# A change to a kernel

A Trainium2 kernel in raw Bass. Each change is traced through the code before it is run; then its result is given, and at the end why.

## The inputs

The reference program's inputs, by name, type and shape:

~~~text
x: float32 [16, 128, 512]
ctx_2048: float32 [16, 128, 512]
g_xattn: float32 [2]
g_ffn: float32 [2]
L0_xattn_Wq: float32 [512, 128]
L0_xattn_Wkv: float32 [1024, 128]
L0_xattn_Wout: float32 [128, 512]
L0_xattn_bout: float32 [128]
L0_ffn_gate_w: float32 [8, 512]
L0_ffn_w1: float32 [8, 512, 2048]
L0_ffn_b1: float32 [8, 2048]
L0_ffn_w2: float32 [8, 2048, 512]
L0_ffn_b2: float32 [8, 512]
L1_ffn_gamma: float32 [512]
L1_ffn_beta: float32 [512]
L1_ffn_mu: float32 [512, 16, 128]
L1_ffn_scale: float32 [1]
L1_ffn_W1: float32 [16, 512, 128]
L1_ffn_b1: float32 [16, 128]
L1_ffn_W2: float32 [16, 128, 512]
L1_ffn_b2: float32 [16, 512]
~~~

## The kernel

This version passes the check below. Parts that the changes do not touch are left out, as marked.

~~~python
from contextlib import ExitStack
import numpy as np
import concourse.bass as bass
from concourse import mybir
F32 = mybir.dt.float32
BF16 = mybir.dt.bfloat16
ALU = mybir.AluOpType
ACT = mybir.ActivationFunctionType
AX_X = mybir.AxisListType.X
B, P, N = 16, 128, 512
HEADS = 8
PAIRS = HEADS // 2
TILES = N // P
LN_EPS = 1e-5
def wait(eng, sem, value):
    if not (isinstance(value, int) and value <= 0):
        eng.wait_ge(sem, value)
def batches(eng, body):
    body(0, True, False)
    with eng.Fori(1, B - 1) as b:
# ... lines 21 to 27 left out
    def sb(self, name, shape, dt=F32):
        return self.ctx.enter_context(self.nc.sbuf_tensor(f"{self.stage}_{name}", shape, dt))
    def ps(self, name):
        return self.ctx.enter_context(self.nc.psum_tensor(f"{self.stage}_{name}", [P, N], F32))
    def sem(self, name):
        self.sems.append(self.ctx.enter_context(self.nc.semaphore(f"{self.stage}_{name}")))
        return self.sems[-1]
# ... lines 35 to 43 left out
def batch_of(dram, b):
    return dram[bass.ds(b, 1)].rearrange("a p n -> (a p) n")
def stage_load(nc, x_dram, gates_dram, X, stats, mean_rstd, gates):
    with ExitStack() as ctx:
        m = Memory(nc, ctx, "load")
# ... lines 49 to 54 left out
        def _(sp):
            sp.dma_start(raw_gates[:, :], gates_dram.partition_broadcast(P)).then_inc(gates_loaded, 16)
            for q in range(4):
                sp.dma_start(X[:, 4 * q:4 * q + 4, :],
                             x_dram[4 * q:4 * q + 4].rearrange("b p n -> p b n")).then_inc(x_loaded[q], 16)
# ... lines 60 to 68 left out
    row_statistics(nc, "ln0", X, stats, mean_rstd)
def row_statistics(nc, name, X, stats, mean_rstd):
    with ExitStack() as ctx:
        m = Memory(nc, ctx, name)
        moments = m.sb("moments", [P, B, 2])
# ... lines 74 to 81 left out
        def _(dve):
            for b in range(B):
                nc.vector.bn_stats(stats[:, b, :], X[:, b, :]).then_inc(row_done, 1)
            dve.wait_ge(row_done, B)
            for b in range(B):
                last = nc.vector.bn_aggr(moments[:, b, :], stats[:, b, :])
                last.then_inc(moments_done, 1)
            dve.wait_ge(moments_done, B)
            nc.vector.tensor_scalar(spread[:, :, :], moments[:, :, 1:2], LN_EPS, None, ALU.add).then_inc(eps_added, 1)
            nc.vector.tensor_copy(mean_rstd[:, :, 0:1], moments[:, :, 0:1]).then_inc(rstd_done, 1)
# ... lines 92 to 98 left out
def stage_attention0(nc, wq_dram, wkv_dram, wout_dram, bout_dram, ctx_dram, X, mean_rstd, gates, ident):
# ... lines 100 to 104 left out
    with ExitStack() as ctx:
# ... lines 106 to 138 left out
        hi_done = m.sem("hi_done")
# ... lines 140 to 153 left out
        def wait_tr_out(eng, s, u):
            if u in DVE_TURNS:
                wait(eng, tr_out_dve, s * len(DVE_TURNS) + turns_before(DVE_TURNS, u) + 1)
            else:
                wait(eng, tr_out_act, s * len(ACT_TURNS) + turns_before(ACT_TURNS, u) + 1)
# ... lines 159 to 287 left out
        def _(act):
            def exp(s, p, u):
# ... lines 290 to 294 left out
                nc.scalar.activation(prob[:, p % 2, u // TILES, u % TILES, :], sim[u % 4][:, :], ACT.Exp,
                                     bias=neg_max[:, at:at + 1], scale=-1.0, accum_out=denom[:, at:at + 1])\
                    .then_inc(exp_done, 1)
            def copy_transposes(s, p, u):
# ... lines 299 to 301 left out
                nc.scalar.activation(prob_t[:, p % 2, u // TILES, u % TILES, :], tr[u % 2][:, :], ACT.Copy)\
                    .then_inc(tr_out_act, 1)
            def q_hi(s, p):
                act.wait_ge(q_ready, s + 1)
                nc.scalar.activation(q_nat[p % 2][0][:, :], misc[:, :], ACT.Copy).then_inc(q_hi_out, 1)
            def k_hi(s, p):
                act.wait_ge(k_ready, s + 1)
                nc.scalar.activation(k_nat[p % 2][0][:, :], misc[:, :], ACT.Copy).then_inc(k_hi_out, 1)
            def o_hi(s, p=None):
                act.wait_ge(av_ready, s + 1)
                nc.scalar.activation(o_s[0][:, s % PAIRS if p is None else p, :], av[:, :], ACT.Copy)\
                    .then_inc(o_hi_out, 1)
            def ctx_hi(b):
                act.wait_ge(cx_loaded, 16 * b + 16)
                wait(act, v_ready, PAIRS * b)
                nc.scalar.activation(cx_s[0][:, :], cx[:, :], ACT.Copy).then_inc(cxhi_done, 1)
# ... lines 318 to 348 left out
        def _(dve):
            def less(out, full, hi):
                return nc.vector.tensor_tensor(out, full, hi, ALU.subtract)
            def split_weights(n, width, dst, sign=1.0):
# ... lines 353 to 355 left out
                nc.vector.tensor_scalar(flat[0], src, sign, None, ALU.mult).then_inc(hi_done, 1)
                dve.wait_ge(hi_done, n + 1)
                nc.vector.scalar_tensor_tensor(out=flat[1], in0=src, scalar=sign, in1=flat[0], op0=ALU.mult,
# ... lines 359 to 361 left out
            def normalise_x(b):
                wait(dve, x_lo_done, b)
                nc.vector.tensor_scalar(xn[:, :], x_at(b), mr_at(b, 0), mr_at(b, 1), ALU.subtract, ALU.mult)\
                    .then_inc(xn_done, 1)
            def x_at(b):
                return X[:, bass.ds(b, 1), :].rearrange("p a n -> p (a n)")
# ... lines 368 to 398 left out
            def normalise(s, p, u):
# ... lines 400 to 402 left out
                nc.vector.tensor_scalar(row, row, inv[:, at:at + 1], None, ALU.mult).then_inc(norm_done, 1)
# ... lines 404 to 412 left out
            def bias_x(b):
                wait(dve, x_done, b)
                nc.vector.tensor_scalar(x_biased[:, :], x_at(b), gated_bout[:, 0:1], None, ALU.add).then_inc(xb_done, 1)
            def update_x(b):
                dve.wait_ge(xb_done, b + 1)
                dve.wait_ge(proj_ready, b + 1)
                nc.vector.scalar_tensor_tensor(out=x_at(b), in0=misc[:, :], scalar=gates[:, 0:1], in1=x_biased[:, :],
                                               op0=ALU.mult, op1=ALU.add).then_inc(x_done, 1)
# ... lines 421 to 428 left out
            nc.vector.tensor_scalar(gated_bout[:, :], bout[:, :], gates[:, 0:1], None, ALU.mult).then_inc(w_split, 1)
# ... lines 430 to 483 left out
def stage_route(nc, gate_dram, iota_dram, X, xt, mean_rstd, gates, ident, chosen, route_gain):
    with ExitStack() as ctx:
# ... lines 486 to 505 left out
        loaded = m.sem("loaded")
# ... lines 507 to 513 left out
        def _(sp):
            sp.dma_start(gate_raw[:, :, :], gate_dram).then_inc(loaded, 16)
            sp.dma_start(iota[:, :], iota_dram.partition_broadcast(P)).then_inc(loaded, 16)
# ... lines 517 to 543 left out
        def _(act):
            for b in range(B):
                act.wait_ge(tr_ready, b + 1)
                nc.scalar.activation(xt[0][:, :, b * P:(b + 1) * P], tr[b % 4][:, :].rearrange("p (t n) -> p t n", t=TILES),
                                     ACT.Copy).then_inc(hi_out, 1)
# ... lines 549 to 551 left out
        def _(dve):
# ... lines 553 to 558 left out
            dve.wait_ge(loaded, 32)
# ... lines 560 to 563 left out
            def normalise(b):
                wait(dve, tr_ready, b - 1)
                nc.vector.tensor_scalar(xn[:, b % 2, :], X[:, b, :], mean_rstd[:, b, 0:1], mean_rstd[:, b, 1:2],
                                        ALU.subtract, ALU.mult).then_inc(xn_done, 1)
# ... lines 568 to 576 left out
            nc.vector.tensor_reduce(token_sum[:, :], logits[:, :, :].rearrange("p b e -> p e b"), AX_X, ALU.add)\
# ... lines 578 to 584 left out
            for k in range(TOP_K):
                step(nc.vector.tensor_scalar(onehot[:, k, :], iota[:, :], index_f[:, k:k + 1], None, ALU.is_equal))
                step(nc.vector.tensor_tensor(picked[:, :, :], logits[:, :, :],
                                             onehot[:, k:k + 1, :].to_broadcast([P, B, E]), ALU.mult))
                step(nc.vector.tensor_reduce(pair[:, k, :], picked[:, :, :], AX_X, ALU.add))
# ... lines 590 to 596 left out
            step(nc.vector.tensor_tensor(largest[:, :], pair[:, 0, :], pair[:, 1, :], ALU.add))
            step(nc.vector.reciprocal(inv[:, :], largest[:, :]))
            step(nc.vector.tensor_scalar(inv[:, :], inv[:, :], gates[:, 2:3], None, ALU.mult))
            for c in range(CHUNKS):
                step(nc.vector.tensor_tensor(route_gain[:, c, :], pair[:, c // (CHUNKS // 2), :], inv[:, :], ALU.mult))
def stage_ffn0(nc, w1_dram, b1_dram, w2_dram, b2_dram, X, xt, chosen, route_gain):
    GROUPS = TOKENS // N
    STEP_UNITS = TILES
    with ExitStack() as ctx:
        m = Memory(nc, ctx, "f0")
        raw = [m.sb(f"raw{i}", [P, TILES, N]) for i in range(2)]
        w1 = [[m.sb(f"w1_{x}{i}", [P, TILES, N], BF16) for x in ("hi", "lo")] for i in range(2)]
        w2 = [[m.sb(f"w2_{x}{i}", [P, TILES, N], BF16) for x in ("hi", "lo")] for i in range(2)]
# ... lines 610 to 621 left out
        def chunks(eng, body):
            body(0, 0, False)
            body(1, 1, False)
            with eng.Fori(1, CHUNKS // 2 - 1) as i:
# ... lines 626 to 630 left out
        def _(sp):
# ... lines 632 to 635 left out
            for c in range(CHUNKS):
# ... lines 637 to 641 left out
                sp.dma_start(raw[0][:, :, :], w1_dram[bass.ds(expert[k], 1), :, f * N:(f + 1) * N]
                             .rearrange("a (t p) n -> p (a t) n", p=P)).then_inc(w1_loaded, 16)
                wait(sp, w_split, 2 * c)
                sp.dma_start(raw[1][:, :, :], w2_dram[bass.ds(expert[k], 1), f * N:(f + 1) * N, :]
                             .rearrange("a (t p) n -> p (a t) n", p=P)).then_inc(w2_loaded, 16)
        @block.tensor
        def _(pe):
            def hidden_units(c, parity, g):
                for ft in range(STEP_UNITS):
# ... lines 651 to 654 left out
                    for dt in range(TILES):
                        for i, j in ((0, 0), (0, 1), (1, 0)):
                            last = nc.tensor.matmul(bank, w1[parity][i][:, dt, cols(ft)], xt[j][:, dt, g * N:(g + 1) * N],
                                                    start=(dt, i, j) == (0, 0, 0), stop=(dt, i, j) == (TILES - 1, 1, 0))
                    last.then_inc(h_ready, 1)
            def output_units(c, parity, g):
                pe.wait_ge(h_split, 4 * STEP_UNITS * c + STEP_UNITS * g + STEP_UNITS)
                for nt in range(STEP_UNITS):
# ... lines 663 to 666 left out
                    for ft in range(TILES):
                        for i, j in ((0, 0), (0, 1), (1, 0)):
                            last = nc.tensor.matmul(bank, h[g % 2][i][:, ft, cols(nt)], w2[parity][j][:, ft, :],
# ... lines 670 to 680 left out
        def _(act):
            def split_hi(c, parity):
                for n, (loaded, w) in enumerate(((w1_loaded, w1), (w2_loaded, w2))):
                    act.wait_ge(loaded, 16 * c + 16)
                    if not (isinstance(c, int) and c < 2):
                        wait(act, y_ready, 16 * c - 16)
                    nc.scalar.activation(w[parity][0][:, :, :], raw[n][:, :, :], ACT.Copy).then_inc(w_hi, 1)
# ... lines 688 to 704 left out
        def _(dve):
            def split_lo(c, parity):
                for n, w in enumerate((w1, w2)):
                    dve.wait_ge(w_hi, 2 * c + n + 1)
                    nc.vector.tensor_tensor(w[parity][1][:, :, :], raw[n][:, :, :], w[parity][0][:, :, :],
# ... lines 710 to 712 left out
            for k in range(TOP_K):
                for b in range(B):
                    if k:
                        dve.wait_ge(b2_added, b + 1)
                    nc.vector.scalar_tensor_tensor(out=X[:, b, :], in0=b2[k][:, :],
                                                   scalar=route_gain[:, k * (CHUNKS // 2), b:b + 1], in1=X[:, b, :],
                                                   op0=ALU.mult, op1=ALU.add).then_inc(b2_added, 1)
# ... lines 720 to 730 left out
            def add_output(c, g):
                for nt in range(STEP_UNITS):
# ... lines 733 to 738 left out
                    nc.vector.scalar_tensor_tensor(
                        out=X[:, b, :], in0=y_ps[nt][:, :],
                        scalar=route_gain[:, bass.ds(c, 1), b:b + 1].rearrange("p a n -> p (a n)"),
                        in1=X[:, b, :], op0=ALU.mult, op1=ALU.add).then_inc(y_added, 1)
# ... lines 743 to 770 left out
def stage_unit_heads(nc, ctx_dram, heads_dram, X, mean_rstd, ident, units):
    with ExitStack() as ctx:
# ... lines 773 to 776 left out
        square = m.sb("square", [P, 2, N])
# ... lines 778 to 787 left out
        hi_done, lo_done = m.sem("hi_done"), m.sem("lo_done")
# ... lines 789 to 804 left out
        def wait_source(eng, turn, job):
            b, i = job // 2, job % 2
            if i:
                eng.wait_ge(cx_loaded[b % 2], 16 * (B // 2 * turn + b // 2 + 1))
            else:
                eng.wait_ge(src_done, B * turn + b + 1)
        @block.scalar
        def _(act):
            for job in range(JOBS):
                wait_source(act, 0, job)
                wait(act, sum_ready, job - 1)
                nc.scalar.activation(square[:, job % 2, :], source(0, job), ACT.Square).then_inc(square_done, 1)
            act.wait_ge(norm_done, 2)
            nc.scalar.activation(norm[:, :, :], norm[:, :, :], ACT.Sqrt).then_inc(sqrt_done, 1)
            for job in range(JOBS):
                act.wait_ge(unit_done, job + 1)
                nc.scalar.activation(units[job % 2][0][:, job // 2, :], unit[:, job % 2, :], ACT.Copy).then_inc(hi_done, 1)
        @block.tensor
        def _(pe):
            pe.wait_ge(heads_loaded, 16)
            for job in range(JOBS):
                b, i = job // 2, job % 2
                pe.wait_ge(square_done, job + 1)
                for t in range(TILES):
                    at = (TILES * b + t) * HEADS
                    last = nc.tensor.matmul(sum_ps[i][:, at:at + HEADS], square[:, i, cols(t)], heads[:, :],
# ... lines 831 to 849 left out
        def _(dve):
            def normalise(turn, b):
# ... lines 852 to 856 left out
                nc.vector.tensor_scalar(src[:, b % 2, :], X[:, b, :], mean_rstd[:, b, 0:1], mean_rstd[:, b, 1:2],
                                        ALU.subtract, ALU.mult).then_inc(src_done, 1)
# ... lines 859 to 867 left out
            for job in range(JOBS):
# ... lines 869 to 872 left out
                wait(dve, lo_done, job - 1)
                wait(dve, hi_done, job - 1)
                nc.vector.tensor_tensor(unit[:, job % 2, :], wide_ps[job % 2][:, :], source(1, job), ALU.mult)\
                    .then_inc(unit_done, 1)
                dve.wait_ge(hi_done, job + 1)
                dve.wait_ge(unit_done, job + 1)
                nc.vector.tensor_tensor(units[job % 2][1][:, job // 2, :], unit[:, job % 2, :],
                                        units[job % 2][0][:, job // 2, :], ALU.subtract).then_inc(lo_done, 1)
def stage_attention1(nc, ctx_dram, stack_dram, pick_dram, X, gates, ident, units):
# ... lines 882 to 884 left out
    with ExitStack() as ctx:
# ... lines 886 to 921 left out
        def two_by_two(eng, body):
            body(0, 0, True, False)
            with eng.Fori(0, (B - 2) // 2) as i:
# ... lines 925 to 990 left out
                        if what == "pick":
                            pick_heads(b - 1, t, bank(parity, n, first)).then_inc(misc_ready, 1)
                        else:
                            prepare(b + 1, 1 - parity, what, t, bank(parity, n, first)).then_inc(misc_ready, 1)
            two_by_two(pe, body)
            values(B - 1, 1, 1, TILES - 1)
            for n, (what, t) in enumerate(FINISH):
                pe.wait_ge(misc_out, LAST + n - 1)
                pick_heads(B - 1, t, misc[(LAST + n) % 2]).then_inc(misc_ready, 1)
        @block.scalar
        def _(act):
            def body(b, parity, first, last):
                for st in range(STEPS):
                    for q in range(GROUP):
                        unit = GROUP * (STEPS * b + st) + q
                        act.wait_ge(sim_ready, unit + 1)
                        if q == 0:
                            wait(act, av_ready, STEPS * b + st - 3)
                        nc.scalar.activation(prob[:, st % TILES, q, :], sim[q][:, :], ACT.Exp, scale=ALPHA)\
                            .then_inc(exp_done, 1)
            two_by_two(act, body)
        @block.vector
        def _(dve):
            for i in range(4):
                dve.wait_ge(stack_loaded, 16 * i + 16)
                nc.vector.tensor_copy(stack[:, i, :, :].rearrange("p t n -> p (t n)"), stack_raw[:, :])\
                    .then_inc(stack_done, 1)
            for i in range(2):
                nc.vector.memset(v[i][:, :, :, :], 1.0).then_inc(ones_done, 1)
                nc.vector.memset(q_stack[i][:, :, :], 0.0).then_inc(ones_done, 1)
            dve.wait_ge(ones_done, 4)
            def prepared(parity, what, t, out):
                if what == "k":
                    return nc.vector.tensor_copy(k_stack[parity][:, t, :], out[:, :])
                if what == "q":
                    nc.vector.tensor_copy(q_stack[parity][0:64, 2 * t, :], out[0:64, :]).then_inc(ones_done, 1)
                    return nc.vector.tensor_copy(q_stack[parity][64:128, 2 * t + 1, :], out[64:128, :])
                return nc.vector.tensor_copy(v[parity][:, :, :, 0:D16],
                                             out[:, :].rearrange("p (t h c) -> p t h c", t=TILES, h=HEADS))
            def finished(b, i, out, n):
                if i == 1:
                    nc.vector.reciprocal(inv[:, :], out[:, :]).then_inc(misc_out, 1)
                    return
                dve.wait_ge(misc_out, n)
                nc.vector.tensor_tensor(attended[:, :], out[:, :], inv[:, :], ALU.mult).then_inc(misc_out, 1)
                dve.wait_ge(misc_out, n + 1)
                row = X[:, bass.ds(b, 1), :].rearrange("p a n -> p (a n)")
                nc.vector.scalar_tensor_tensor(out=row, in0=attended[:, :], scalar=gates[:, 1:2], in1=row,
                                               op0=ALU.mult, op1=ALU.add).then_inc(x_done, 1)
            def values_out(b, g):
                dve.wait_ge(av_ready, STEPS * b + TILES * g + TILES)
                nc.vector.tensor_copy(summed[:, g, :], av[g][:, :]).then_inc(av_out, 1)
            for n, (what, t) in enumerate(PREPARE):
                dve.wait_ge(misc_ready, n + 1)
                prepared(0, what, t, misc[n % 2]).then_inc(misc_out, 1)
            def body(b, parity, first, last):
                for st in range(STEPS):
                    if st == 1 and not first:
                        values_out(b - 1, 1)
                    if st == 5:
                        values_out(b, 0)
                    for n, at, what, t in uses(first, last):
                        if at != st:
                            continue
                        dve.wait_ge(misc_ready, use(b, n, first) + 1)
                        if what == "pick":
                            finished(b - 1, t, bank(parity, n, first), use(b, n, first))
                        else:
                            prepared(1 - parity, what, t, bank(parity, n, first)).then_inc(misc_out, 1)
            two_by_two(dve, body)
            values_out(B - 1, 1)
            for n, (what, t) in enumerate(FINISH):
                dve.wait_ge(misc_ready, LAST + n + 1)
                finished(B - 1, t, misc[(LAST + n) % 2], LAST + n)
            dve.wait_ge(x_done, B)
EXPERTS, SLOTS1, HID = 16, 128, 128
ES = EXPERTS * SLOTS1
QUADS = ES // N
def stage_soft_prepare(nc, gamma_dram, beta_dram, scale_dram, mu_dram, w1_dram, w2_dram, X, token_scale, split,
                       x_dram, xln_dram):
# ... lines 1071 to 1077 stand in the diff
        spread = m.sb("spread", [P, B, 1])
# ... lines 1079 to 1096 stand in the diff
            m.sem(x) for x in ("ones_done", "mu_squared", "sum_ready", "mu_clamped"))
        mu_sqrt_done, mu_inv_done, unit_done = m.sem("mu_sqrt_done"), m.sem("mu_inv_done"), m.sem("unit_done")
        block = m.block()
# ... lines 1100 to 1124 stand in the diff
            for c in range(QUADS):
                pe.wait_ge(mu_squared, c + 1)
                wait(pe, mu_clamped, c)
                for t in range(TILES):
                    last = nc.tensor.matmul(sum_ps[:, :], ones[:, :], square[:, t, :], start=t == 0, stop=t == TILES - 1)
                last.then_inc(sum_ready, 1)
# ... lines 1131 to 1145 stand in the diff
                split_hi(W2, c)
                act.wait_ge(unit_done, c + 1)
                split_hi(MU, c)
# ... lines 1149 to 1155 stand in the diff
        @block.gpsimd
# ... lines 1157 to 1167 stand in the diff
        @block.vector
        def _(dve):
            nc.vector.memset(ones[:, :], 1.0).then_inc(ones_done, 1)
            for b in range(B):
                nc.vector.bn_stats(stats[:, b, :], X[:, b, :]).then_inc(row_done, 1)
            dve.wait_ge(row_done, B)
            for b in range(B):
                nc.vector.bn_aggr(moments[:, b, :], stats[:, b, :]).then_inc(moments_done, 1)
            dve.wait_ge(moments_done, B)
            variance = moments[:, :, 1:2]
            nc.vector.tensor_scalar(spread[:, :, :], variance, LN_EPS, None, ALU.add).then_inc(spread_done, 1)
            dve.wait_ge(sqrt_done, 1)
            nc.vector.reciprocal(rstd[:, :, :], spread[:, :, :]).then_inc(small, 1)
            dve.wait_ge(small, 1)
            nc.vector.tensor_tensor(rstd2[:, :, :], variance, rstd[:, :, :], ALU.mult).then_inc(small, 1)
            dve.wait_ge(small, 2)
            nc.vector.tensor_tensor(rstd2[:, :, :], rstd2[:, :, :], rstd[:, :, :], ALU.mult).then_inc(small, 1)
            dve.wait_ge(small, 3)
            nc.vector.tensor_scalar(spread[:, :, :], rstd2[:, :, :], LN_EPS, None, ALU.add).then_inc(spread_done, 1)
            dve.wait_ge(sqrt_done, 2)
            nc.vector.reciprocal(rstd2[:, :, :], spread[:, :, :]).then_inc(small, 1)
# ... lines 1189 to 1200 stand in the diff
                nc.vector.tensor_scalar(mu_length[:, :], sum_ps[:, :], 1e-24, None, ALU.max).then_inc(mu_clamped, 1)
                split_lo(W1, c)
                dve.wait_ge(mu_sqrt_done, c + 1)
# ... lines 1204 to 1213 stand in the diff
            nc.vector.reciprocal(length[:, :], length[:, :]).then_inc(small, 1)
            dve.wait_ge(small, 6)
            dve.wait_ge(loaded, 48)
            nc.vector.tensor_scalar(token_scale[:, :], length[:, :], scale[:, 0:1], None, ALU.mult).then_inc(small, 1)
            dve.wait_ge(small, 7)
def stage_soft(nc, x_dram, xln_dram, b1_dram, b2_dram, out_dram, gates, ident, token_scale, split, X):
    mu, w1, w2 = split
    with ExitStack() as ctx:
        m = Memory(nc, ctx, "so")
        b1 = m.sb("b1", [P, ES])
        b2 = m.sb("b2", [EXPERTS, N])
        x = m.sb("x", [P, N])
        x_out = m.sb("x_out", [P, N])
        xln = m.sb("xln", [P, N])
        xt = [m.sb(f"xt_{i}", [P, TILES, P], BF16) for i in ("hi", "lo")]
        logits, combine, dispatch_flat, hidden = (X[:, QUADS * i:QUADS * i + QUADS, :].rearrange("p q n -> p (q n)")
                                                  for i in range(4))
        dispatch_t = dispatch_flat.rearrange("p (e n) -> p e n", e=EXPERTS)
        xw = [m.sb(f"xw_{i}", [P, ES], BF16) for i in ("hi", "lo")]
        disp = [m.sb(f"disp_{i}", [P, ES], BF16) for i in ("hi", "lo")]
        comb_t = [m.sb(f"comb_t_{i}", [P, ES], BF16) for i in ("hi", "lo")]
        h = [m.sb(f"h_{i}", [P, ES], BF16) for i in ("hi", "lo")]
        g = [m.sb(f"g_{i}", [P, ES], BF16) for i in ("hi", "lo")]
        neg_scale = m.sb("neg_scale", [P, 1])
        neg_row_max = m.sb("neg_row_max", [P, 1])
        row_sum = m.sb("row_sum", [P, 1])
        out_gain = m.sb("out_gain", [P, 2])
        neg_slot_max = m.sb("neg_slot_max", [P, EXPERTS])
        slot_sum = m.sb("slot_sum", [P, EXPERTS])
        slot_inv = m.sb("slot_inv", [P, EXPERTS])
        comb_sum = m.sb("comb_sum", [P, EXPERTS])
        comb_sum_t = m.sb("comb_sum_t", [EXPERTS, P])
        big = [m.ps(f"big{i}") for i in range(2)]
        tr = [m.ps(f"tr{i}") for i in range(2)]
        small = [m.ps(f"small{i}") for i in range(2)]
        x_ps = m.ps("x_ps")
        out_ps = m.ps("out_ps")
        scale_negated = m.sem("scale_negated")
        b_loaded, x_loaded, xln_loaded, stored = m.sem("b_loaded"), m.sem("x_loaded"), m.sem("xln_loaded"), m.sem("stored")
        xt_ready, xt_hi, xt_lo = m.sem("xt_ready"), m.sem("xt_hi"), m.sem("xt_lo")
        logits_ready, logits_out = m.sem("logits_ready"), m.sem("logits_out")
        xw_ready, xw_hi, xw_lo = m.sem("xw_ready"), m.sem("xw_hi"), m.sem("xw_lo")
        row_max, combine_done = m.sem("row_max"), m.sem("combine_done")
        lt_ready, slot_max, dispatch_done, slot_inverted = m.sem("lt_ready"), m.sem("slot_max"), m.sem("dispatch_done"), m.sem("slot_inverted")
        disp_ready, disp_hi, disp_lo = m.sem("disp_ready"), m.sem("disp_hi"), m.sem("disp_lo")
        comb_ready, comb_hi, comb_lo = m.sem("comb_ready"), m.sem("comb_hi"), m.sem("comb_lo")
        comb_summed, comb_sum_ready, comb_sum_out = m.sem("comb_summed"), m.sem("comb_sum_ready"), m.sem("comb_sum_out")
        h_ready, h_biased, gelu_done, h_hi, h_lo = m.sem("h_ready"), m.sem("h_biased"), m.sem("gelu_done"), m.sem("h_hi"), m.sem("h_lo")
        g_ready, g_hi, g_lo = m.sem("g_ready"), m.sem("g_hi"), m.sem("g_lo")
        out_ready, gain_done, out_done = m.sem("out_ready"), m.sem("gain_done"), m.sem("out_done")
        block = m.block()
        def loop(eng, body):
            body(0)
            with eng.Fori(1, B - 1) as b:
                body(b)
        @block.sync
        def _(sp):
            def store(b):
                sp.wait_ge(out_done, b + 1)
                sp.dma_start(batch_of(out_dram, b), x_out[:, :]).then_inc(stored, 16)
            sp.dma_start(b1[:, :], b1_dram.partition_broadcast(P)).then_inc(b_loaded, 16)
            sp.dma_start(b2[:, :], b2_dram).then_inc(b_loaded, 16)
            sp.dma_start(xln[:, :], xln_dram[0]).then_inc(xln_loaded, 16)
            sp.dma_start(x[:, :], x_dram[0]).then_inc(x_loaded, 16)
            sp.wait_ge(xt_ready, 1)
            sp.dma_start(xln[:, :], xln_dram[1]).then_inc(xln_loaded, 16)
            def next_xln(b):
                sp.wait_ge(xt_ready, b + 2)
                sp.dma_start(xln[:, :], batch_of(xln_dram, b + 2)).then_inc(xln_loaded, 16)
            def store_and_next_x(b):
                store(b)
                sp.wait_ge(stored, 16 * b + 16)
                sp.dma_start(x[:, :], batch_of(x_dram, b + 1)).then_inc(x_loaded, 16)
            def body(b):
                next_xln(b)
                store_and_next_x(b)
            body(0)
            with sp.Fori(1, B - 2) as b:
                body(b)
            store_and_next_x(B - 2)
            store(B - 1)
            sp.wait_ge(stored, 16 * B)
        @block.tensor
        def _(pe):
# ... lines 1298 to 1301 left out
            def transpose_x(b):
                pe.wait_ge(xln_loaded, 16 * b + 16)
                wait(pe, comb_sum_out, b - 1)
                for t in range(TILES):
                    last = nc.tensor.transpose(x_ps[:, cols(t)], xln[:, cols(t)], ident[:, :])
# ... lines 1307 to 1312 left out
            def make_logits(b, c):
# ... lines 1314 to 1318 left out
                times(mu, c, big[c % 2][:, :]).then_inc(logits_ready, 1)
            def make_xw(b, c):
# ... lines 1321 to 1324 left out
                times(w1, c, big[c % 2][:, :]).then_inc(xw_ready, 1)
# ... lines 1326 to 1377 left out
            def make_out(b, c):
# ... lines 1379 to 1383 left out
                for e in range(4 * c, 4 * c + 4):
                    last = three(out_ps[:, :], [a[:, cols(e)] for a in g], [w[:, e, :] for w in w2],
                                 start=False, stop=e == EXPERTS - 1)
                if c == QUADS - 1:
# ... lines 1388 to 1390 left out
            for c in range(QUADS):
                make_logits(0, c)
            for c in range(QUADS):
                make_xw(0, c)
            for c in range(QUADS):
# ... lines 1396 to 1432 left out
            for c in range(QUADS):
                transpose_dispatch(B - 1, c)
            for c in range(QUADS):
                transpose_combine(B - 1, c)
            for c in range(QUADS):
                make_h(B - 1, c)
            transpose_sums(B - 1, B)
            for c in range(QUADS):
                make_g(B - 1, c)
            for c in range(QUADS):
                make_out(B - 1, c)
        @block.scalar
        def _(act):
            def hi(ready, count, out, bank, done):
                act.wait_ge(ready, count)
                nc.scalar.activation(out, bank, ACT.Copy).then_inc(done, 1)
# ... lines 1449 to 1451 left out
            def scale_logits(b, c):
# ... lines 1453 to 1457 left out
                nc.scalar.activation(logits[:, cols(c, N)], big[c % 2][:, :], ACT.Copy,
# ... lines 1459 to 1474 left out
            def exp_combine(b):
# ... lines 1476 to 1479 left out
                nc.scalar.activation(combine[:, :], logits[:, :], ACT.Exp, bias=neg_row_max[:, :], scale=-1.0,
                                     accum_out=row_sum[:, :]).then_inc(combine_done, 1)
            def exp_dispatch(b, c):
# ... lines 1483 to 1485 left out
                for i in range(4):
                    e = 4 * c + i
                    nc.scalar.activation(dispatch_t[:, e, :], tr[c % 2][:, cols(i)], ACT.Exp,
                                         bias=neg_slot_max[:, e:e + 1], scale=-1.0,
                                         accum_out=slot_sum[:, e:e + 1]).then_inc(dispatch_done, 1)
            x_hi(0)
            for c in range(QUADS):
                scale_logits(0, c)
            for c in range(QUADS):
                xw_hi_out(0, c)
            exp_combine(0)
            for c in range(QUADS):
# ... lines 1498 to 1530 left out
            for c in range(QUADS):
                disp_hi_out(B - 1, c)
            for c in range(QUADS):
                comb_hi_out(B - 1, c)
            for c in range(QUADS):
                gelu(B - 1, c)
            for c in range(QUADS):
                g_hi_out(B - 1, c)
        @block.vector
        def _(dve):
            def lo(hi_done, count, out, bank, hi, done):
                dve.wait_ge(hi_done, count)
# ... lines 1543 to 1546 left out
            def quad_lo(hi_done, b, c, dst, bank, done):
                lo(hi_done, 4 * b + c + 1, dst[1][:, cols(c, N)], bank[c % 2][:, :], dst[0][:, cols(c, N)], done)
# ... lines 1549 to 1557 left out
            def sum_combine(b):
                dve.wait_ge(combine_done, b + 1)
                wait(dve, comb_sum_ready, b)
                nc.vector.tensor_reduce(comb_sum[:, :], combine[:, :].rearrange("p (e s) -> p e s", e=EXPERTS), AX_X, ALU.add)\
# ... lines 1562 to 1566 left out
            def bias_h(b, c):
# ... lines 1568 to 1575 left out
                for i in range(4):
                    nc.vector.scalar_tensor_tensor(out=hidden[:, cols(e + i)], in0=small[c % 2][:, cols(i)],
                                                   scalar=slot_inv[:, e + i:e + i + 1], in1=b1[:, cols(e + i)],
                                                   op0=ALU.mult, op1=ALU.add).then_inc(h_biased, 1)
# ... lines 1580 to 1584 left out
            def finish(b):
# ... lines 1586 to 1589 left out
                nc.vector.tensor_scalar(out_gain[:, 1:2], out_gain[:, 0:1], gates[:, 3:4], None, ALU.mult)\
                    .then_inc(gain_done, 1)
            def add_out(b):
# ... lines 1593 to 1595 left out
                nc.vector.scalar_tensor_tensor(out=x_out[:, :], in0=out_ps[:, :], scalar=out_gain[:, 1:2], in1=x[:, :],
                                               op0=ALU.mult, op1=ALU.add).then_inc(out_done, 1)
            def negate_scale(b):
                wait(dve, logits_out, 4 * b)
                nc.vector.tensor_scalar(neg_scale[:, :], token_scale[:, bass.ds(b, 1)], -1.0, None, ALU.mult)\
# ... lines 1601 to 1604 left out
            for c in range(QUADS):
                quad_lo(xw_hi, 0, c, xw, big, xw_lo)
            for c in range(QUADS):
                max_of_slots(0, c)
            dve.wait_ge(b_loaded, 32)
            def body(b):
                negate_scale(b + 1)
                x_lo(b + 1)
                for c in range(QUADS):
# ... lines 1614 to 1647 left out
            for c in range(QUADS):
# ... lines 1649 to 1652 left out
            for c in range(QUADS):
                quad_lo(comb_hi, B - 1, c, comb_t, tr, comb_lo)
            for c in range(QUADS):
                bias_h(B - 1, c)
            for c in range(QUADS):
                split_h(B - 1, c)
            sums_out(B - 1)
            for c in range(QUADS):
# ... lines 1661 to 1663 left out
def program(nc, ins, out, stages=9):
    with ExitStack() as ctx:
# ... lines 1666 to 1669 left out
        loaded = m.sem("ident_loaded")
        x_dram = nc.dram_tensor("x_between", (B, P, N), F32, kind="Internal").ap()
        xln_dram = nc.dram_tensor("xln_between", (B, P, N), F32, kind="Internal").ap()
        with nc.Block() as block:
            @block.sync
            def _(sp):
                sp.dma_start(ident[:, :], ins["ident"]).then_inc(loaded, 16)
                sp.wait_ge(loaded, 16)
        with ExitStack() as resident:
            mr = Memory(nc, resident, "resident")
            X = mr.sb("x", [P, B, N])
            stats = mr.sb("stats", [P, B, 6])
            mean_rstd = mr.sb("mean_rstd", [P, B, 2])
            stage_load(nc, ins["x"], ins["gates"], X, stats, mean_rstd, gates)
            if stages >= 1:
                stage_attention0(nc, ins["wq"], ins["wkv"], ins["wout"], ins["bout"], ins["ctx"], X, mean_rstd, gates, ident)
            if stages >= 2:
                with ExitStack() as stage2:
# ... lines 1688 to 1691 left out
                    row_statistics(nc, "ln1", X, stats, mean_rstd)
                    stage_route(nc, ins["gate"], ins["iota"], X, xt, mean_rstd, gates, ident, chosen, route_gain)
                    stage_ffn0(nc, ins["w1"], ins["b1"], ins["w2"], ins["b2"], X, xt, chosen, route_gain)
            if stages >= 3:
                with ExitStack() as stage3:
                    m3 = Memory(nc, stage3, "unit_heads")
                    units = [[m3.sb(f"{t}_{x}", [P, B, N], BF16) for x in ("hi", "lo")] for t in ("q", "k")]
                    row_statistics(nc, "ln2", X, stats, mean_rstd)
                    stage_unit_heads(nc, ins["ctx"], ins["heads"], X, mean_rstd, ident, units)
                    stage_attention1(nc, ins["ctx"], ins["stack"], ins["pick"], X, gates, ident, units)
            if stages < 4:
                stored = m.sem("stored")
                with nc.Block() as block:
                    @block.sync
                    def _(sp):
                        sp.dma_start(out.rearrange("b p n -> p b n"), X[:, :, :]).then_inc(stored, 16)
                        sp.wait_ge(stored, 16)
                return
            m4 = Memory(nc, resident, "soft")
            split = [[m4.sb(f"{t}_{x}", [P, EXPERTS, N], BF16) for x in ("hi", "lo")] for t in ("mu", "w1", "w2")]
            stage_soft_prepare(nc, ins["gamma"], ins["beta"], ins["scale"], ins["mu"], ins["soft_w1"], ins["soft_w2"], X,
                               token_scale, split, x_dram, xln_dram)
            stage_soft(nc, x_dram, xln_dram, ins["soft_b1"], ins["soft_b2"], out, gates, ident, token_scale, split, X)
def pieces(w):
    return np.ascontiguousarray(w.reshape(TILES, P, QUADS, N).transpose(1, 2, 0, 3).reshape(P, QUADS * TILES, N))
def layouts(i):
    a = {k: np.ascontiguousarray(np.asarray(v)) for k, v in i.items()}
    stack, pick, heads = head_selectors()
    return {
# ... lines 1721 to 1727 left out
        "gamma": a["L1_ffn_gamma"][None, :], "beta": a["L1_ffn_beta"][None, :], "scale": a["L1_ffn_scale"][None, :],
        "mu": pieces(a["L1_ffn_mu"].reshape(N, ES)),
# ... lines 1730 to 1734 left out
        "w1": a["L0_ffn_w1"], "w2": a["L0_ffn_w2"], "b2": a["L0_ffn_b2"],
# ... lines 1736 to 1749 left out
~~~

## The check

Each version is built for the chip and then run in the instruction-level simulator with its race detector on. The run must end, and the outputs must be finite and agree with the reference within bounds. A version can fail by a data race, a semaphore race, a deadlock, NaN or inf, wrong values, a read of memory that it has not written, or a refusal by the build. The simulator fills memory that was never written with NaN and refuses most reads of bytes that still belong to an earlier tile.

## Change 1, to the kernel above

~~~diff
--- before.py
+++ after.py
@@ -1071,7 +1071,8 @@
     with ExitStack() as ctx:
         m = Memory(nc, ctx, "sp")
         gamma, beta, scale = m.sb("gamma", [P, N]), m.sb("beta", [P, N]), m.sb("scale", [P, 1])
-        xln = m.sb("xln", [P, B, N])
+        RING = B // 2
+        xln = m.sb("xln", [P, RING, N])
         xln_square = m.sb("xln_square", [P, N])
         stats = m.sb("stats", [P, B, 6])
         moments = m.sb("moments", [P, B, 2])
@@ -1079,18 +1080,19 @@
         rstd = m.sb("rstd", [P, B, 1])
         rstd2 = m.sb("rstd2", [P, B, 1])
         length = m.sb("length", [P, B])
-        raw = [m.sb(f"raw_{x}", [P, TILES, N]) for x in ("mu", "w1", "w2")]
+        raw = [[m.sb(f"raw_{x}", [P, TILES, N]) for x in names] for names in (("mu0", "mu1"), ("w1",), ("w2",))]
         square = m.sb("square", [P, TILES, N])
         ones = m.sb("ones", [P, P])
         mu_length = m.sb("mu_length", [P, N])
         mu_inv = m.sb("mu_inv", [P, N])
         sum_ps = m.ps("sum")
-        loaded, stored = m.sem("loaded"), m.sem("stored")
+        loaded, x_stored = m.sem("loaded"), m.sem("x_stored")
+        stored = [m.sem(f"stored{i}") for i in range(4)]
         row_done, moments_done, small, spread_done, sqrt_done = (
             m.sem(x) for x in ("row_done", "moments_done", "small", "spread_done", "sqrt_done"))
         centred, by_gamma, xln_done, squared, clamped = (
             m.sem(x) for x in ("centred", "by_gamma", "xln_done", "squared", "clamped"))
-        raw_loaded = [m.sem(f"raw_loaded_{x}") for x in ("mu", "w1", "w2")]
+        raw_loaded = [[m.sem(f"raw_loaded_{x}") for x in names] for names in (("mu0", "mu1"), ("w1",), ("w2",))]
         hi_done = [m.sem(f"hi_done_{x}") for x in ("mu", "w1", "w2")]
         lo_done = [m.sem(f"lo_done_{x}") for x in ("mu", "w1", "w2")]
         ones_done, mu_squared, sum_ready, mu_clamped = (
@@ -1100,25 +1102,37 @@
         MU, W1, W2 = range(3)
         def quad(c):
             return slice(TILES * c, TILES * c + TILES)
+        def wait_raw(eng, w, c):
+            eng.wait_ge(raw_loaded[w][c % len(raw[w])], 16 * (c // len(raw[w])) + 16)
+        def buffer(w, c):
+            return raw[w][c % len(raw[w])][:, :, :]
         @block.sync
         def _(sp):
-            for c in range(QUADS):
-                for w, dram in ((MU, mu_dram), (W1, w1_dram), (W2, w2_dram)):
-                    wait(sp, lo_done[w], c)
-                    sp.dma_start(raw[w][:, :, :], dram[:, quad(c), :]).then_inc(raw_loaded[w], 16)
+            def load(w, c):
+                wait(sp, lo_done[w], c - len(raw[w]) + 1)
+                sp.dma_start(buffer(w, c), (mu_dram, w1_dram, w2_dram)[w][:, quad(c), :])\
+                    .then_inc(raw_loaded[w][c % len(raw[w])], 16)
+            load(MU, 0)
+            for c in range(QUADS):
+                load(W1, c)
+                load(W2, c)
+                if c + 1 < QUADS:
+                    load(MU, c + 1)
                 if c == 0:
                     sp.dma_start(gamma[:, :], gamma_dram.partition_broadcast(P)).then_inc(loaded, 16)
                     sp.dma_start(beta[:, :], beta_dram.partition_broadcast(P)).then_inc(loaded, 16)
                     sp.dma_start(scale[:, :], scale_dram.partition_broadcast(P)).then_inc(loaded, 16)
-                    sp.dma_start(x_dram.rearrange("b p n -> p b n"), X[:, :, :]).then_inc(stored, 16)
+                    sp.dma_start(x_dram.rearrange("b p n -> p b n"), X[:, :, :]).then_inc(x_stored, 16)
                 else:
                     for b in range(4 * c - 4, 4 * c):
                         sp.wait_ge(xln_done, b + 1)
-                        sp.dma_start(xln_dram[b], xln[:, b, :]).then_inc(stored, 16)
+                        sp.dma_start(xln_dram[b], xln[:, b % RING, :]).then_inc(stored[b // 4], 16)
             for b in range(B - 4, B):
                 sp.wait_ge(xln_done, b + 1)
-                sp.dma_start(xln_dram[b], xln[:, b, :]).then_inc(stored, 16)
-            sp.wait_ge(stored, 16 * (B + 1))
+                sp.dma_start(xln_dram[b], xln[:, b % RING, :]).then_inc(stored[b // 4], 16)
+            sp.wait_ge(x_stored, 16)
+            for group in stored:
+                sp.wait_ge(group, 64)
         @block.tensor
         def _(pe):
             pe.wait_ge(ones_done, 1)
@@ -1131,15 +1145,15 @@
         @block.scalar
         def _(act):
             def split_hi(w, c):
-                act.wait_ge(raw_loaded[w], 16 * c + 16)
-                nc.scalar.activation(split[w][0][:, quad(c), :], raw[w][:, :, :], ACT.Copy).then_inc(hi_done[w], 1)
+                wait_raw(act, w, c)
+                nc.scalar.activation(split[w][0][:, quad(c), :], buffer(w, c), ACT.Copy).then_inc(hi_done[w], 1)
             for n in range(2):
                 act.wait_ge(spread_done, n + 1)
                 nc.scalar.activation(spread[:, :, :], spread[:, :, :], ACT.Sqrt).then_inc(sqrt_done, 1)
             for c in range(QUADS):
-                act.wait_ge(raw_loaded[MU], 16 * c + 16)
+                wait_raw(act, MU, c)
                 wait(act, sum_ready, c)
-                nc.scalar.activation(square[:, :, :], raw[MU][:, :, :], ACT.Square).then_inc(mu_squared, 1)
+                nc.scalar.activation(square[:, :, :], buffer(MU, c), ACT.Square).then_inc(mu_squared, 1)
                 split_hi(W1, c)
                 act.wait_ge(mu_clamped, c + 1)
                 nc.scalar.activation(mu_length[:, :], mu_length[:, :], ACT.Sqrt).then_inc(mu_sqrt_done, 1)
@@ -1149,7 +1163,7 @@
                 for b in range(4 * c, 4 * c + 4):
                     act.wait_ge(xln_done, b + 1)
                     wait(act, squared, b)
-                    nc.scalar.activation(xln_square[:, :], xln[:, b, :], ACT.Square, accum_out=length[:, b:b + 1])\
+                    nc.scalar.activation(xln_square[:, :], xln[:, b % RING, :], ACT.Square, accum_out=length[:, b:b + 1])\
                         .then_inc(squared, 1)
             act.wait_ge(clamped, 1)
             nc.scalar.activation(length[:, :], length[:, :], ACT.Sqrt).then_inc(sqrt_done, 1)
@@ -1157,11 +1171,11 @@
         def _(pool):
             def plus_beta(b):
                 pool.wait_ge(by_gamma, b + 1)
-                nc.gpsimd.tensor_tensor(xln[:, b, :], xln[:, b, :], beta[:, :], ALU.add).then_inc(xln_done, 1)
+                nc.gpsimd.tensor_tensor(xln[:, b % RING, :], xln[:, b % RING, :], beta[:, :], ALU.add).then_inc(xln_done, 1)
             pool.wait_ge(loaded, 48)
             for b in range(B):
                 pool.wait_ge(centred, b + 1)
-                nc.gpsimd.tensor_tensor(xln[:, b, :], xln[:, b, :], gamma[:, :], ALU.mult).then_inc(by_gamma, 1)
+                nc.gpsimd.tensor_tensor(xln[:, b % RING, :], xln[:, b % RING, :], gamma[:, :], ALU.mult).then_inc(by_gamma, 1)
                 if b:
                     plus_beta(b - 1)
             plus_beta(B - 1)
@@ -1189,12 +1203,17 @@
             dve.wait_ge(small, 4)
             nc.vector.tensor_tensor(rstd[:, :, :], rstd[:, :, :], rstd2[:, :, :], ALU.mult).then_inc(small, 1)
             dve.wait_ge(small, 5)
-            for b in range(B):
-                nc.vector.tensor_scalar(xln[:, b, :], X[:, b, :], moments[:, b, 0:1], rstd[:, b, :],
+            def centre(b):
+                if b >= RING:
+                    dve.wait_ge(stored[(b - RING) // 4], 64)
+                wait(dve, squared, b - RING + 1)
+                nc.vector.tensor_scalar(xln[:, b % RING, :], X[:, b, :], moments[:, b, 0:1], rstd[:, b, :],
                                         ALU.subtract, ALU.mult).then_inc(centred, 1)
+            for b in range(RING):
+                centre(b)
             def split_lo(w, c):
                 dve.wait_ge(hi_done[w], c + 1)
-                nc.vector.tensor_tensor(split[w][1][:, quad(c), :], raw[w][:, :, :], split[w][0][:, quad(c), :],
+                nc.vector.tensor_tensor(split[w][1][:, quad(c), :], buffer(w, c), split[w][0][:, quad(c), :],
                                         ALU.subtract).then_inc(lo_done[w], 1)
             for c in range(QUADS):
                 dve.wait_ge(sum_ready, c + 1)
@@ -1204,10 +1223,14 @@
                 nc.vector.reciprocal(mu_inv[:, :], mu_length[:, :]).then_inc(mu_inv_done, 1)
                 dve.wait_ge(mu_inv_done, c + 1)
                 for t in range(TILES):
-                    last = nc.vector.tensor_tensor(raw[MU][:, t, :], raw[MU][:, t, :], mu_inv[:, :], ALU.mult)
+                    last = nc.vector.tensor_tensor(raw[MU][c % 2][:, t, :], raw[MU][c % 2][:, t, :], mu_inv[:, :],
+                                                   ALU.mult)
                 last.then_inc(unit_done, 1)
                 split_lo(W2, c)
                 split_lo(MU, c)
+                if 0 < c < 3:
+                    for b in range(RING + 4 * c - 4, RING + 4 * c):
+                        centre(b)
             dve.wait_ge(squared, B)
             nc.vector.tensor_scalar(length[:, :], length[:, :], 1e-24, None, ALU.max).then_inc(clamped, 1)
             dve.wait_ge(sqrt_done, 3)
~~~

### Trace

1. Hunks in order.
   - `xln` goes from `[P, B, N]` to `[P, RING, N]`, RING = 8.
   - `raw` becomes a nested list: two buffers for MU, one each for W1 and W2.
   - `stored` splits into `x_stored` and four `stored` semaphores; `raw_loaded` gets one per buffer.
   - `wait_raw` and `buffer` index by `c % len(raw[w])`.
   - SP gets `load(w, c)`, loads MU one quad ahead, stores from slot `b % RING`, and waits on the new semaphores at its end.
   - ACT uses the new names for loads, splits and `xln` squares.
   - Pool uses `b % RING`.
   - DVE gets `centre(b)`: 0..7 up front, 8..11 after c = 1, 12..15 after c = 2. `raw[MU][c % 2]` is normalised in place.

2. Space. `xln` falls from 16·512·4 = 32768 to 16384 bytes per partition; the second MU buffer adds 4·512·4 = 8192. The net is 8192 bytes less. Semaphores: `stored` 1 becomes `x_stored` plus four (+4), and `raw_loaded` 3 becomes 4 (+1). The stage prints a few dozen. The names `raw_mu0`, `raw_mu1`, `stored0`..`stored3`, `x_stored` do not collide within the stage.

3. Who fills each raw buffer, and is a reader's wait for the right trip? `wait_raw` for MU: c = 0 waits buffer 0 at 16, c = 1 buffer 1 at 16, c = 2 buffer 0 at 32, c = 3 buffer 1 at 32. The loads increment the same indices. For W1, length 1 gives `16 * c + 16`. Each semaphore has one DMA in flight at a time: the second MU load on buffer 0 is issued after `lo_done[MU]` ≥ 1, which follows ACT's wait at 16. The full 16 can therefore only mean that load.

4. Is a raw buffer overwritten early? `wait(sp, lo_done[w], c - len(raw[w]) + 1)`: MU c = 1 gives 0 and is skipped, since buffer 1 is fresh; c = 2 needs 1; c = 3 needs 2. W1 and W2 need c. `split_lo` waits `hi_done[w]` ≥ c + 1, and ACT's `split_hi(MU, c)` follows `unit_done` ≥ c + 1 and, in ACT's order, the Square of the same quad. So `lo_done` covers the Square, the in-place multiply, the hi copy and the lo subtraction.

5. Does DVE touch `raw[MU][c % 2]` before it is loaded or while ACT squares it? DVE waits `sum_ready` ≥ c + 1; PE waits `mu_squared` ≥ c + 1; that increment is on the Square reading `buffer(MU, c)` after `wait_raw`. The multiply is therefore after both load and Square. The lo subtraction sees the multiply through `unit_done`, ACT and `hi_done`, so the same-engine read after write also has a semaphore path.

6. Ring overwrite, `centre(8)` on slot 0. Earlier users after `centre(0)` are store 0, square 0 and Pool's two operations on b = 0. `if b >= RING: dve.wait_ge(stored[(b - RING) // 4], 64)` waits `stored[0]` at 64, and exactly four stores (b = 0..3) add 16 each there, so 64 means that all four landed. `wait(dve, squared, b - RING + 1)` gives 1, so square 0 is done. Pool's add is before store 0 through `xln_done` ≥ 1. For b = 11: `squared` ≥ 4. For b = 12: `stored[1]`, `squared` ≥ 5. For b = 15: `squared` ≥ 8. Slots 4..7 are covered by stores 4..7 in group 1. b = 7 gives 0 and is skipped, its slot being fresh.

7. New data in the ring: Pool waits `centred` ≥ b + 1 before the multiply, `by_gamma` ≥ b + 1 before the add; ACT and SP wait `xln_done` ≥ b + 1. All these counts keep the global b, and each has a single issuing engine working in b order. Slot 0 for b = 8 is read by store 8 only at `xln_done` ≥ 9. Pool's instructions on one b use the same partitions and a semaphore, so the Trainium skill's warning on the GPSIMD page about unordered Q7 cores is met.

8. Deadlock, first trip. SP issues MU0, W1 0, W2 0, MU1, gamma, beta, scale and the X store with no blocking wait. Pool passes `loaded` ≥ 48. DVE centres 0..7, then c = 0 needs `sum_ready` 1, from ACT's Square 0. ACT's squares 0..3 need `xln_done` 4; Pool's `plus_beta(3)` runs in trip b = 4, needing `centred` 5, present.

9. Trip c = 1. SP: W1 needs `lo_done[W1]` 1, W2 1, MU2 needs `lo_done[MU]` 1, all from DVE's c = 0; then stores 0..3 on `xln_done` 4. Pool lags by one: `plus_beta(7)` runs only after `centred` 9. ACT's square 7 in c = 1 thus needs `centre(8)`. Does DVE reach `centre(8)` without square 7? It needs `split_lo(MU, 1)`, whose `hi_done[MU]` 2 comes from `split_hi(MU, c)` ahead of squares 4..7, then `stored[0]`, from SP's stores 0..3, and `squared` 1..4 for b = 8..11, from ACT's c = 0. The cycle does not close.

10. Trip c = 2. ACT starts after square 7, which `centre(8)` freed. DVE reaches `centre(12)` needing `stored[1]` = 64: SP's W1 2, W2 2 and MU3 need `lo_done` 2, given in DVE's c = 1, and stores 4..7 need `xln_done` 8. `squared` 5..8 comes from ACT's c = 1. Square 11 needs `plus_beta(11)`, hence `centred` 13, given by `centre(12)`, which needs no square above 7.

11. Trip c = 3. W1 and W2 need `lo_done` 3 from DVE's c = 2, no MU load. Stores 8..11 need `xln_done` 12. `plus_beta(15)` follows the loop with `centred` 16. Squares 12..15 finish, `squared` = 16, and the end of DVE proceeds. `if 0 < c < 3` covers b = 8..15 exactly once.

12. End of stage. SP waits `x_stored` ≥ 16 and each group at 64, totalling 17 DMAs as before. `X` is read by the late centres, but only the next stage overwrites it, after DVE has waited `squared` 16. `moments` and `rstd` are not rewritten after `small` 5, so late centres use the same values. The block-end code in `Memory` is left out; the verdict does not use it.

13. Operand legality: `centre` keeps the passing shapes `[P, N]` with two fp32 pointer scalars, and the SBUF operands all start at partition 0. The new slices stay inside 8 slots and two buffers.

14. Weighing: no fault was found. The riskiest access is `centre(8..15)` overwriting ring slots under stores and squares, closed by the `stored` wait at 64 together with `wait(dve, squared, b - RING + 1)`; the riskiest wait chain, Pool's one-behind add against ACT's square 7, opens because `centre(8)` needs only squares of trip 0. The forecast is a pass.

Verdict before the run: it passes the check (chance of passing: 93 in 100).

### Result

The version passed the check.

## Why change 1 passed

A near version failed with a semaphore race:

~~~text
SemaphoreRace: Activation (I-11364) waits for semaphore $225 sp_raw_loaded_mu >= 16, which can be met by SP (I-11273) (incremented it to 16) and also by SP (I-11276) (incremented it to 32): on hardware the wait may pass after either.
~~~

From that version to this one (the hunks that bear on the fault; 2 others are left out):

~~~diff
--- before.py
+++ after.py
@@ -1087,10 +1087,11 @@
         mu_inv = m.sb("mu_inv", [P, N])
         sum_ps = m.ps("sum")
-        loaded, stored, x_stored = m.sem("loaded"), m.sem("stored"), m.sem("x_stored")
+        loaded, x_stored = m.sem("loaded"), m.sem("x_stored")
+        stored = [m.sem(f"stored{i}") for i in range(4)]
         row_done, moments_done, small, spread_done, sqrt_done = (
             m.sem(x) for x in ("row_done", "moments_done", "small", "spread_done", "sqrt_done"))
         centred, by_gamma, xln_done, squared, clamped = (
             m.sem(x) for x in ("centred", "by_gamma", "xln_done", "squared", "clamped"))
-        raw_loaded = [m.sem(f"raw_loaded_{x}") for x in ("mu", "w1", "w2")]
+        raw_loaded = [[m.sem(f"raw_loaded_{x}") for x in names] for names in (("mu0", "mu1"), ("w1",), ("w2",))]
         hi_done = [m.sem(f"hi_done_{x}") for x in ("mu", "w1", "w2")]
         lo_done = [m.sem(f"lo_done_{x}") for x in ("mu", "w1", "w2")]
@@ -1102,4 +1103,6 @@
         def quad(c):
             return slice(TILES * c, TILES * c + TILES)
+        def wait_raw(eng, w, c):
+            eng.wait_ge(raw_loaded[w][c % len(raw[w])], 16 * (c // len(raw[w])) + 16)
         def buffer(w, c):
             return raw[w][c % len(raw[w])][:, :, :]
@@ -1108,5 +1111,6 @@
             def load(w, c):
                 wait(sp, lo_done[w], c - len(raw[w]) + 1)
-                sp.dma_start(buffer(w, c), (mu_dram, w1_dram, w2_dram)[w][:, quad(c), :]).then_inc(raw_loaded[w], 16)
+                sp.dma_start(buffer(w, c), (mu_dram, w1_dram, w2_dram)[w][:, quad(c), :])\
+                    .then_inc(raw_loaded[w][c % len(raw[w])], 16)
             load(MU, 0)
             for c in range(QUADS):
@@ -1141,5 +1146,5 @@
         def _(act):
             def split_hi(w, c):
-                act.wait_ge(raw_loaded[w], 16 * c + 16)
+                wait_raw(act, w, c)
                 nc.scalar.activation(split[w][0][:, quad(c), :], buffer(w, c), ACT.Copy).then_inc(hi_done[w], 1)
             for n in range(2):
@@ -1147,5 +1152,5 @@
                 nc.scalar.activation(spread[:, :, :], spread[:, :, :], ACT.Sqrt).then_inc(sqrt_done, 1)
             for c in range(QUADS):
-                act.wait_ge(raw_loaded[MU], 16 * c + 16)
+                wait_raw(act, MU, c)
                 wait(act, sum_ready, c)
                 nc.scalar.activation(square[:, :, :], buffer(MU, c), ACT.Square).then_inc(mu_squared, 1)
~~~

The easiest break is the MU prefetch. `load(MU, 0)` and `load(MU, c + 1)` at c = 0 are both issued without a wait, because `wait(sp, lo_done[w], c - len(raw[w]) + 1)` has targets -1 and 0. Two loads are then in flight on SP.

The near version let both increment one `raw_loaded[MU]` by 16. Its message says that the wait for 16 can be met by I-11273 or I-11276. These are likely the loads of quads 0 and 1, with the W1 and W2 loads between. I-11364 is likely the first MU Square, whose wait was `act.wait_ge(raw_loaded[MU], 16 * c + 16)`.

This version gives each buffer its own semaphore, `raw_loaded[w][c % len(raw[w])]`, and `wait_raw` counts trips of that buffer: 16 for quads 0 and 1, 32 for quads 2 and 3. The next load on buffer 0 needs `lo_done[MU]` ≥ 1, which follows ACT's wait at 16, so only one increment can meet each wait.

The rule comes from the message. The Trainium skill's DMA page supports it: with two DMAs in flight on one semaphore, an intermediate count does not tell whose data has landed. One semaphore per in-flight slot is its remedy. The near version on a chip: not run.

The trace in hindsight. The forecast was right. Step 3 decided it: it gave each MU buffer its own waits (16, 16, 32, 32) and showed one DMA in flight per semaphore, which is what the near version lacked. Steps 6 and 8 to 11 recount correctly: `centre(8)` needs `stored[0]` at 64 and `squared` 1, `centre(12)` needs `stored[1]` and `squared` 5, and `plus_beta(7)` needs `centred` 9. Step 14 ranked the ring above the load semaphores, where the near version broke, though step 3 had closed that place. The pass settles in the simulator the doubts on the ring and the wait chain; it settles nothing about a chip. The left-out block-end code carried no step.

To carry over. When a change adds a second buffer so that the next load is issued before the previous one is waited for, check that no wait can be met by either load: here each buffer has its own DMA semaphore, waits count that buffer's trips, and its next load follows a wait on its last one.
